# A change to a kernel

A Trainium2 kernel in raw Bass. Each change is traced through the code before it is run; then its result is given, and at the end why.

## The inputs

From the reference program:

~~~python
kernel_name = 'mk_seq_preln_d2_jaxref_r4_1acac3'
~~~

The reference program's inputs, by name, type and shape:

~~~text
L0_attn_x: float32 [4, 2048, 256]
L0_attn_ln1_w: float32 [256]
L0_attn_mu_r: float32 [256]
L0_attn_mu_k: float32 [256]
L0_attn_mu_v: float32 [256]
L0_attn_mu_w: float32 [256]
L0_attn_mu_g: float32 [256]
L0_attn_Wr: float32 [256, 256]
L0_attn_Wk: float32 [256, 256]
L0_attn_Wv: float32 [256, 256]
L0_attn_Wg: float32 [256, 256]
L0_attn_Wo: float32 [256, 256]
L0_attn_w0: float32 [256]
L0_attn_wA: float32 [256, 64]
L0_attn_wB: float32 [64, 256]
L0_attn_u: float32 [16, 16]
L0_attn_gn_w: float32 [16, 16]
L0_attn_gn_b: float32 [16, 16]
L0_attn_ln2_w: float32 [256]
L0_attn_ffn_w1: float32 [256, 1024]
L0_attn_ffn_w2: float32 [1024, 256]
L0_ffn_shared_up: float32 [2, 128, 256]
L0_ffn_shared_down: float32 [2, 256, 128]
L0_ffn_routed_up: float32 [16, 128, 256]
L0_ffn_routed_down: float32 [16, 256, 128]
L0_ffn_router_w: float32 [16, 256]
L1_attn_W_in: float32 [1024, 256]
L1_attn_W_conv: float32 [512, 1, 4]
L1_attn_b_conv: float32 [512]
L1_attn_W_x: float32 [32, 512]
L1_attn_W_dt: float32 [512, 512]
L1_attn_b_dt: float32 [512]
L1_attn_W_out: float32 [256, 512]
L1_attn_A_log: float32 [512, 16]
L1_attn_D: float32 [512]
L1_ffn_router_w0: float32 [256, 32]
L1_ffn_wg0: float32 [32, 256, 128]
L1_ffn_wu0: float32 [32, 256, 128]
L1_ffn_wd0: float32 [32, 128, 256]
L1_ffn_router_w1: float32 [256, 32]
L1_ffn_wg1: float32 [32, 256, 128]
L1_ffn_wu1: float32 [32, 256, 128]
L1_ffn_wd1: float32 [32, 128, 256]
~~~

## The kernel

This version passes the check below. Parts that the changes do not touch are left out, as marked.

~~~python
from contextlib import ExitStack
import concourse.bass as bass
from concourse import mybir
P = 128
ALU = mybir.AluOpType
ACT = mybir.ActivationFunctionType
F32 = mybir.dt.float32
EPS_LN = 1e-5
EPS_RMS = 1e-6
EPS_GN = 1e-5
LANE_STEP = 8192
A_COLS = ("mu_r", "mu_k", "mu_v", "mu_w", "mu_g", "ln1_w", "ln2_w", "w0", "u")
A_COLS_BY_VALUE = ("gn_w", "gn_b")
class Mark:
    def __init__(self, lane, ordinal, body):
        self.lane, self.ordinal, self.body = lane, ordinal, body
class Lane:
    def __init__(self, nc, engine, name, stack):
        self.engine = engine
        self.sem = stack.enter_context(nc.semaphore(name))
        self.pause = stack.enter_context(nc.semaphore(name + "_pause"))
        self.base, self.count, self.waited, self.body, self.last = 0, 0, {}, 0, None
    def begin(self, base, body):
        self.base, self.count, self.waited, self.body = base, 0, {}, body
    def mark(self, instruction):
        self.count += 1
        instruction.then_inc(self.sem, 1)
        self.last = Mark(self, self.count, self.body)
        return self.last
    def after(self, *marks):
        for m in marks:
            if m is None or m.body != self.body or self.waited.get(m.lane, 0) >= m.ordinal:
                continue
            self.waited[m.lane] = m.ordinal
            self.engine.wait_ge(m.lane.sem, m.lane.base + m.ordinal)
    def after_alone(self, *marks):
        self.after(*marks)
        self.engine.sem_inc(self.pause, 1)
    def finish(self):
        assert self.count < LANE_STEP
        if self.count:
            self.engine.wait_ge(self.sem, self.base + self.count)
        self.engine.sem_inc(self.sem, LANE_STEP - self.count)
class Lanes:
    def __init__(self, nc, phase, stack):
        self.pe = Lane(nc, nc.tensor, f"{phase}_pe", stack)
        self.act = Lane(nc, nc.scalar, f"{phase}_act", stack)
        self.dve = Lane(nc, nc.vector, f"{phase}_dve", stack)
        self.pool = Lane(nc, nc.gpsimd, f"{phase}_pool", stack)
        self.sp = Lane(nc, nc.sync, f"{phase}_sp", stack)
        self.all = [self.pe, self.act, self.dve, self.pool, self.sp]
        self.bodies = 0
    def begin(self, index):
        self.bodies += 1
        for lane in self.all:
            lane.begin(index * LANE_STEP + 1, self.bodies)
        for lane in self.all:
            for other in self.all:
                if other is not lane:
                    lane.engine.wait_ge(other.sem, other.base)
        self.sp.engine.sem_inc(self.sp.pause, 1)
    def prime(self):
        for lane in self.all:
            lane.engine.sem_inc(lane.sem, 1)
    def finish(self):
        for lane in self.all:
            lane.finish()
    def so_far(self):
        return [lane.last for lane in self.all if lane.last is not None]
class Banks:
    def __init__(self, tensor, first, count):
        self.tensor, self.first, self.count, self.turn = tensor, first, count, 0
        self.freed = [None] * count
    def begin(self):
        self.turn, self.freed = 0, [None] * self.count
    def take(self, lane):
        i = self.turn % self.count
        self.turn += 1
        assert self.freed[i] != "held"
        lane.after(self.freed[i])
        self.freed[i] = "held"
        return i, self.tensor[:, self.first + i, :]
    def claim(self, lane):
        while all(f == "held" for f in self.freed):
            yield
        while self.freed[self.turn % self.count] == "held":
            self.turn += 1
        return self.take(lane)
class Shared:
    def __init__(self, tensor):
        self.tensor, self.readers = tensor, []
    def claim(self, *lanes):
        for lane in lanes:
            lane.after(*self.readers)
        self.readers = []
class Background:
    def __init__(self, *streams):
        self.streams = [[rate, 0.0, list(stages)] for rate, stages in streams]
    def pull(self):
        for stream in self.streams:
            stream[1] += stream[0]
            while stream[1] >= 1 and stream[2]:
                stream[1] -= 1
                self.advance(stream[2])
            stream[1] = min(stream[1], 1.0)
    @staticmethod
    def advance(stages):
        try:
            next(stages[0])
        except StopIteration:
            stages.pop(0)
    def advance_all(self):
        for _, _, stages in self.streams:
            if stages:
                self.advance(stages)
    def drain(self, until=lambda: False):
        while any(stages for _, _, stages in self.streams) and not until():
            self.advance_all()
def abreast(*stages):
    stages = list(stages)
    while stages:
        for stage in list(stages):
            try:
                next(stage)
            except StopIteration:
                stages.remove(stage)
            yield
def load(nc, sem, pairs):
    for dst, src in pairs:
        nc.sync.dma_start(dst, src).then_inc(sem, 16)
    return 16 * len(pairs)
class Columns:
    sent = 0
def matmuls(nc, out, pairs):
    for n, (lhsT, rhs) in enumerate(pairs):
        Columns.sent += 2 * max(P, out.shape[1])
        last = nc.tensor.matmul(out, lhsT, rhs, start=(n == 0), stop=(n == len(pairs) - 1))
    return last
def layer0_phase(nc, psum, consts, I, L, sems, x_in, x_out, second_layer):
    C, D, H, DK, LORA, F = 512, 256, 16, 16, 64, 1024
    E, SH, TOP = 16, 2, 4
    KB, TL, HP, FB = D // P, C // P, P // DK, F // P
    NCH = x_in.shape[0] * x_in.shape[1] // C
    HALF = C // 2
    with ExitStack() as st, ExitStack() as scanning:
        sb = lambda name, shape, dt=F32: st.enter_context(nc.sbuf_tensor("a_" + name, shape, dt))
        brief = lambda name, shape, dt=F32: scanning.enter_context(nc.sbuf_tensor("a_" + name, shape, dt, side="right"))
        sem = lambda name: sems.enter_context(nc.semaphore("a_" + name))
        pe, act, dve, pool, sp = L.pe, L.act, L.dve, L.pool, L.sp
        s_load, s_mid, s_late, s_xa, s_vout, s_gout = sem("load"), sem("mid"), sem("late"), sem("xa"), sem("vout"), sem("gout")
        s_xb, s_store = ([sem(f"{n}{i}") for i in range(2)] for n in ("xb", "store"))
        W = {n: brief(n, [P, KB, D]) for n in ("Wr", "Wk", "Wv", "Wg")}
        W["Wo"] = sb("Wo", [P, KB, D])
        wA, wB = brief("wA", [P, KB, LORA]), brief("wB", [LORA, D])
        w1, w2 = sb("w1", [P, KB, F]), sb("w2", [P, FB, D])
        W_up, W_down = sb("W_up", [P, SH + E, KB, P]), sb("W_down", [P, SH + E, D])
        W_router = sb("W_router", [P, KB, E])
        same_head, of_head, to_value = sb("same_head", [P, P]), sb("of_head", [P, P]), sb("to_value", [P, DK // 4, 32])
        centre = sb("centre", [P, P])
        chunk_mask = sb("chunk_mask", [P, NCH + 1])
        names = A_COLS + A_COLS_BY_VALUE
        col_pack = sb("cols", [P, len(names), KB])
        cols = {n: col_pack[:, i, :] for i, n in enumerate(names)}
        ident, neghalf = consts["ident"], consts["neghalf"]
        rk = [brief(f"rk{i}", [P, 2, KB, C]) for i in range(2)]
        rv = [brief("rv0", [P, KB, C]), sb("rv1", [P, KB, C])]
        decay = [brief(f"decay{i}", [P, KB, C + 1]) for i in range(2)]
        gate = [brief("gate0", [P, KB, C]), sb("gate1", [P, KB, C])]
        NV, NS, NP = 6, 4, 6
        kv, S, prod = brief("kv", [P, NV, C + 1]), brief("S", [P, NS, C + 1]), brief("prod", [P, NP, C])
        v_rows = nc.dram_tensor("v_rows", (2, D, C), F32).ap()
        s_vrep = [sem(f"vrep{i}") for i in range(NV)]
        carry = sb("carry", [P, KB * DK])
        o, sq = sb("o", [P, KB, C]), sb("sq", [P, C])
        xa = sb("xa", [P, TL, D])
        x1 = xa
        xb = [sb(f"xb{i}", [P, TL, D]) for i in range(2)]
        ha, hb_ = brief("ha", [P, TL, D]), sb("hb", [P, TL, D])
        hT, xx = brief("hT", [P, KB, C + 1]), ha[:, :, :].rearrange("p t d -> p (t d)").rearrange("p (k c) -> p k c", k=KB)
        xm = [brief(f"xm{i}", [P, KB, C]) for i in range(2)]
        xT = [sb(f"xT{i}", [P, KB, C]) for i in range(2)]
        NHE, NHF, NG = 4, 2, 3
        hid_e, hid_f = sb("hid_e", [P, NHE, C]), sb("hid_f", [P, NHF, C])
        lora = sb("lora", [LORA, C])
        gates, gT = sb("gates", [P, TL, E]), lora[0:E, :]
        g_rows = nc.dram_tensor("g_rows", (2, E, C), F32).ap()
        g_rep, s_grep = sb("g_rep", [P, NG, C]), [sem(f"grep{i}") for i in range(NG)]
        small = lambda n: [sb(f"{n}{i}", [P, TL]) for i in range(3)]
        stats, mv = ([sb(f"{n}{i}", [P, TL, w]) for i in range(3)] for n, w in (("stats", 6), ("mv", 2)))
        rstd, shift, ms = small("rstd"), small("shift"), small("ms")
        ln_rstd, ln_shift = small("ln_rstd"), small("ln_shift")
        roots = sb("roots", [P, 2 * TL])
        ssq, eps_gn, eps_rms = sb("ssq", [P, TL]), consts["eps"], sb("eps_rms", [P, 1])
        R = {n: sb("router_" + n, w) for n, w in (("peak", [P, TL]), ("total", [P, TL]), ("prob", [P, TL, E]), ("best", [P, TL, 8]), ("chosen", [P, TL, E]))}
        L.prime()
        chunks_in = x_in.rearrange("b (c t p) d -> p (b c) t d", p=P, t=TL)
        nc.sync.dma_start(xa[:, :, :], chunks_in[:, 0, :, :]).then_inc(s_xa, 16)
        loaded_first = load(nc, s_load, [(ident[:, :], I["ident"]), (col_pack[:, :, :], I["a_cols"]), (chunk_mask[:, :], I["chunk_mask"])])
        loaded_mid = load(nc, s_mid, [(wA[:, :, :], I["a_wA"]), (wB[:, :], I["L0_attn_wB"])] + [(W[n][:, :, :], I["a_" + n]) for n in ("Wk", "Wr", "Wv", "Wg")] +
                          [(of_head[:, :], I["of_head"]), (to_value[:, :, :], I["to_value"]), (same_head[:, :], I["same_head"])])
        loaded_late = load(nc, s_late, [(W["Wo"][:, :, :], I["a_Wo"]), (w1[:, :, :], I["a_w1"]), (w2[:, :, :], I["a_w2"]),
                                        (W_up[:, :, :, :], I["b_up"]), (W_down[:, :, :], I["b_down"]), (W_router[:, :, :], I["b_router"])])
        L.begin(0)
        dve.mark(nc.vector.memset(neghalf[:, :], -0.5))
        dve.mark(nc.vector.memset(eps_gn[:, :], EPS_GN))
        m_set = dve.mark(nc.vector.memset(eps_rms[:, :], EPS_RMS))
        assert EPS_GN == EPS_LN
        dve.mark(nc.vector.memset(carry[:, :], 0.0))
        dve.mark(nc.vector.memset(hT[:, :, C], 0.0))
        dve.mark(nc.vector.memset(kv[:, :, 0], 0.0))
        for i in range(2):
            m_first = dve.mark(nc.vector.memset(decay[i][:, :, 0], 1.0))
        dve.engine.wait_ge(s_load, loaded_first)
        dve.after(m_first)
        dve.mark(nc.vector.tensor_scalar(col_pack[:, len(A_COLS):, :], col_pack[:, len(A_COLS):, :], 0.5, None, ALU.mult))
        for lane in (act, pool):
            lane.after(m_set)
        for lane in (act, pe):
            lane.engine.wait_ge(s_load, loaded_first)
        chunk_of = lambda view, c: view[:, c, :, :]
        chunks_out = x_out.rearrange("(c t p) d -> p c t d", p=P, t=TL)
        OB, EB, FD, G = 0, Banks(psum, 2, 2), Banks(psum, 4, 1), Banks(psum, 5, 3)
        flat = lambda ap: ap.rearrange("p a b -> p (a b)")
        m_done, in_small, now, ends = {}, [], [0], []
        def is_done(*names):
            return all(n in m_done for n in names)
        def rest(steps):
            until = now[0] + steps
            for _ in range(3 * steps):
                if now[0] >= until:
                    break
                yield
# ... lines 233 to 248 left out
        def log_root(v, square, eps, m):
            nc.scalar.preload_act_table_set("natural_log_exp_and_others")
            act.after(m)
            m = act.mark(nc.scalar.activation(v[:, :], square, ACT.Ln, bias=eps[:, 0:1]))
            act.after(m)
            return act.mark(nc.scalar.activation(v[:, :], v[:, :], ACT.Exp, scale=-0.5))
        def shifted(i, scale, m):
            dve.after(m)
            return dve.mark(nc.vector.scalar_tensor_tensor(out=shift[i][:, :], in0=mv[i][:, :, 0], scalar=-1.0, in1=scale, op0=ALU.mult, op1=ALU.mult))
        def scaled(dst, src, scale, bias):
            for t in range(TL):
                if t == TL // 2:
                    yield
                if bias is None:
                    m = act.mark(nc.scalar.activation(dst[:, t, :], src[:, t, :], ACT.Copy, scale=scale[:, t:t + 1]))
                else:
                    m = act.mark(nc.scalar.activation(dst[:, t, :], src[:, t, :], ACT.Identity, scale=scale[:, t:t + 1], bias=bias[:, t:t + 1]))
            return m
        def transposed(src, dst, m_src, scale=None):
            marks = []
            for kb in range(KB):
                i, bank = yield from G.claim(pe)
                pe.after(m_src)
                for t in range(TL):
                    m = nc.tensor.transpose(bank[:, t * P:(t + 1) * P], src[:, t, kb * P:(kb + 1) * P], ident[:, :])
                Columns.sent += TL * P
                m = pe.mark(m)
                yield
# ... lines 277 to 284 left out
        def load_xa(c):
            sp.after(m_done.get(("xa free", c - 1)), *(m_done["x1 free", c - 3] if c >= 3 else []))
            nc.sync.dma_start(xa[:, :, :], chunk_of(chunks_in, c)).then_inc(s_xa, 16)
        def load_xb(c):
            slot = c % 2
            if c >= 2:
                sp.engine.wait_ge(s_store[slot], 16 * (c // 2))
            nc.sync.dma_start(xb[slot][:, :, :], chunk_of(chunks_in, c)).then_inc(s_xb[slot], 16)
        def before(c):
# ... lines 294 to 311 left out
            act.after(m_halo)
            marks = yield from transposed(ha, lambda kb: hT[:, kb, 1:C + 1], m, lambda kb: cols["ln1_w"][:, kb:kb + 1])
            yield
            m_xx = []
            for kb in range(KB):
                dve.after(*marks)
                m_xx.append(dve.mark(nc.vector.tensor_tensor(xx[:, kb, :], hT[:, kb, 0:C], hT[:, kb, 1:C + 1], ALU.subtract)))
            xm_free = [m_done.get(("xm free", c - 1, i)) for i in range(2)]
            def mixed(n, mu):
                buf = xm[n % 2]
                dve.after(xm_free[n % 2])
                for kb in range(KB):
                    dve.after(m_xx[kb])
                    m = dve.mark(nc.vector.scalar_tensor_tensor(out=buf[:, kb, :], in0=xx[:, kb, :], scalar=cols[mu][:, kb:kb + 1],
                                                                in1=hT[:, kb, 1:C + 1], op0=ALU.mult, op1=ALU.add))
                return buf, m
            def project(n, mu, w, dst, free):
                buf, m_x = mixed(n, mu)
                yield
                for ob in range(KB):
                    i, bank = yield from G.claim(pe)
                    pe.after(m_x)
                    m = xm_free[n % 2] = pe.mark(matmuls(nc, bank, [(w[:, kb, ob * P:(ob + 1) * P], buf[:, kb, :]) for kb in range(KB)]))
                    yield
                    act.after(m, *free)
                    m = G.freed[i] = act.mark(nc.scalar.copy(dst[:, ob, :], bank))
                return m
            while c >= 2 and not is_done(("scanned", c - 2)):
                yield
            scanned = m_done.get(("scanned", c - 2), [])
            buf, m = mixed(0, "mu_w")
            yield
            while in_small:
                yield
            in_small.append("lora")
            i, bank = yield from G.claim(pe)
            if c == 0:
                pe.engine.wait_ge(s_mid, loaded_mid)
                dve.engine.wait_ge(s_mid, loaded_mid)
                m_done["centre"] = dve.mark(nc.vector.tensor_tensor(centre[:, :], ident[:, :], same_head[:, :], ALU.subtract))
            pe.after(m)
            m = xm_free[0] = pe.mark(matmuls(nc, bank[0:LORA, :], [(wA[:, kb, :], buf[:, kb, :]) for kb in range(KB)]))
            yield
            act.after(m)
            if m_done.get("stored gates", 0):
                act.engine.wait_ge(s_gout, 16 * m_done["stored gates"])
            m_lora = G.freed[i] = act.mark(nc.scalar.activation(lora[:, :], bank[0:LORA, :], ACT.Tanh))
            yield
            products = []
            for ob in range(KB):
                i, bank = yield from G.claim(pe)
                pe.after(m_lora)
                m = m_done["lora free"] = pe.mark(matmuls(nc, bank, [(wB[:, ob * P:(ob + 1) * P], lora[:, :])]))
                products.append((i, bank, m))
            yield
            for ob, (i, bank, m) in enumerate(products):
                act.after(m, *scanned)
                m = G.freed[i] = act.mark(nc.scalar.activation(decay[slot][:, ob, 1:C + 1], bank, ACT.Exp, bias=cols["w0"][:, ob:ob + 1]))
                act.after(m)
                m_decay = act.mark(nc.scalar.activation(decay[slot][:, ob, 1:C + 1], decay[slot][:, ob, 1:C + 1], ACT.Exp, scale=-1.0))
            in_small.clear()
            yield
            m_k = yield from project(1, "mu_k", W["Wk"], kT, scanned)
            m_r = yield from project(2, "mu_r", W["Wr"], rT, scanned)
            yield from rest(2)
            ruk = xm[1]
            dve.after(m_r, m_k, xm_free[1])
            for kb in range(KB):
                m_ruk = dve.mark(nc.vector.scalar_tensor_tensor(out=ruk[:, kb, :], in0=rT[:, kb, :], scalar=cols["u"][:, kb:kb + 1],
                                                                in1=kT[:, kb, :], op0=ALU.mult, op1=ALU.mult))
            while c >= 2 and not is_done(("normed", c - 2, 1)):
                yield
            normed = [m_done.get(("normed", c - 2, kb)) for kb in range(KB)]
            xm_free[1] = m_ruk
            buf, m_x = mixed(4, "mu_v")
            yield
            for ob in range(KB):
                i, bank = yield from G.claim(pe)
                pe.after(m_x)
                m = xm_free[0] = pe.mark(matmuls(nc, bank, [(W["Wv"][:, kb, ob * P:(ob + 1) * P], buf[:, kb, :]) for kb in range(KB)]))
                yield
                act.after(m, *normed)
                m_v = G.freed[i] = act.mark(nc.scalar.copy(vT[:, ob, :], bank))
            yield
            sp.after(m_v)
            nc.sync.dma_start(v_rows[slot].rearrange("(k p) t -> p k t", p=P), vT[:, :, :]).then_inc(s_vout, 16)
            m_done["stored", c] = True
            if c == 0:
                m_done["ready", c] = [m_k, m_r, m_decay]
            buf, m_x = mixed(6, "mu_g")
            m_done["mixed", c] = m_x
            yield
            for ob in range(KB):
                i, bank = yield from G.claim(pe)
                pe.after(m_x)
                m = xm_free[0] = pe.mark(matmuls(nc, bank, [(W["Wg"][:, kb, ob * P:(ob + 1) * P], buf[:, kb, :]) for kb in range(KB)]))
                yield
                act.after(m, *normed)
                m = act.mark(nc.scalar.activation(gate[slot][:, ob, :], bank, ACT.Tanh, scale=0.5))
                yield from rest(1)
                dve.after(m)
                m = G.freed[i] = dve.mark(nc.vector.scalar_tensor_tensor(out=gate[slot][:, ob, :], in0=gate[slot][:, ob, :], scalar=1.0, in1=bank,
                                                                         op0=ALU.add, op1=ALU.mult))
                m_done["gate", c, ob] = m
            for kb in range(KB):
                i, bank = yield from G.claim(pe)
                pe.after(m_ruk)
                m = xm_free[1] = pe.mark(matmuls(nc, bank, [(of_head[:, :], ruk[:, kb, :])]))
                yield from rest(1)
                dve.after(m, m_v)
# ... lines 422 to 424 left out
            for i in range(2):
                m_done["xm free", c, i] = xm_free[i]
            m_done["ready", c] = [m_k, m_r, m_decay]
        def head_norm(c, kb):
# ... lines 429 to 450 left out
            act.after(m)
            m = G.freed[i] = act.mark(nc.scalar.activation(sqk, bank, ACT.Ln, bias=eps_gn[:, 0:1]))
            act.after(m)
            m = act.mark(nc.scalar.activation(sqk, sqk, ACT.Exp, scale=-0.5))
            yield from rest(1)
            dve.after(m, m_even)
            m = m_done["o free bank", c, kb] = dve.mark(nc.vector.scalar_tensor_tensor(out=ok, in0=psum[:, OB + kb, :], scalar=cols["gn_w"][:, kb:kb + 1],
                                                                                       in1=sqk, op0=ALU.mult, op1=ALU.mult))
            dve.after(m, m_done["gate", c, kb])
            m = dve.mark(nc.vector.scalar_tensor_tensor(out=ok, in0=ok, scalar=cols["gn_b"][:, kb:kb + 1], in1=gate[slot][:, kb, :], op0=ALU.add, op1=ALU.mult))
            m_done["normed", c, kb] = m
        def attention_out(c):
# ... lines 463 to 470 left out
            yield from rest(1)
            products = []
            for half in range(2):
                i, bank = yield from G.claim(pe)
                pe.after(m_done["normed", c, 0], m_done["normed", c, 1])
                for t in range(2):
                    at = (2 * half + t) * P
                    m = matmuls(nc, bank[:, t * D:(t + 1) * D], [(o[:, kb, at:at + P], W["Wo"][:, kb, :]) for kb in range(KB)])
                products.append((i, bank, pe.mark(m)))
                if half == 1:
                    m_done["o free", c] = products[half][2]
                yield
            while c + 2 < NCH and not is_done(("xa free", c + 2)):
# ... lines 484 to 488 left out
            m_added = []
            for half, (i, bank, m) in enumerate(products):
                dve.after(m, m_x1)
                part = flat(x1[:, 2 * half:2 * half + 2, :])
                m = G.freed[i] = dve.mark(nc.vector.tensor_tensor(part, part, bank, ALU.add))
                m_added.append(m)
# ... lines 495 to 514 left out
            h2T = xT[slot]
            marks = yield from transposed(hb_, lambda kb: h2T[:, kb, :], m, lambda kb: cols["ln2_w"][:, kb:kb + 1])
            m_done["hb free", c] = marks[-1]
            m_done["h2T", c] = marks
        def feed_forward(c):
            slot = c % 2
            marks, h2T = m_done["h2T", c], xT[slot]
            hid = {}
            for half in range(2):
                for f in range(FB // 2 + 1):
                    if f < FB // 2:
                        i, bank = yield from G.claim(pe)
                        pe.after(*marks)
                        for s in range(2):
                            at = (2 * f + s) * P
                            m = matmuls(nc, bank[:, s * HALF:(s + 1) * HALF], [(w1[:, kb, at:at + P], h2T[:, kb, half * HALF:(half + 1) * HALF]) for kb in range(KB)])
                        m = pe.mark(m)
                        if half == 1 and f == FB // 2 - 1:
                            m_done["h2T free", c] = m
                    yield
# ... lines 535 to 538 left out
                    if f > 0:
                        r = (f - 1) % NHF
                        pe.after(hid[r])
                        for s in range(2):
                            for t in range(2):
                                first, final = f == 1 and s == 0 and t == 0, f == FB // 2 and s == 1 and t == 1
                                m_down = nc.tensor.matmul(sums[:, t * D:(t + 1) * D], hid_f[:, r, s * HALF + t * P:s * HALF + (t + 1) * P], w2[:, 2 * (f - 1) + s, :],
                                                          start=first, stop=final, skip_group_check=True)
                        Columns.sent += 8 * D
                        m_down = m_done["hid_f free", r] = pe.mark(m_down)
                    yield
                    if f < FB // 2:
                        r = f % NHF
                        act.after(m, m_done.get(("hid_f free", r)))
                        hid[r] = G.freed[i] = act.mark(nc.scalar.activation(hid_f[:, r, :], bank, ACT.Gelu))
                ends.append(feed_forward_out(c, half, j, sums, m_down))
        def feed_forward_out(c, half, j, sums, m_down):
            yield from rest(1)
            dve.after(m_down, m_done["summed x", c])
            part = flat(xb[c % 2][:, 2 * half:2 * half + 2, :])
            FD.freed[j] = m_done["mid", c, half] = dve.mark(nc.vector.tensor_tensor(part, part, sums, ALU.add))
        def expert_inputs(c):
            slot = c % 2
# ... lines 562 to 590 left out
            act.after(m)
            m = act.mark(nc.scalar.activation(prob[:, :, :], prob[:, :, :], ACT.Exp))
            yield from rest(1)
            dve.after(m, m_done.get(("gates free", c - 1)))
# ... lines 595 to 613 left out
            for t in range(TL):
                m = nc.tensor.transpose(bank[0:E, t * P:(t + 1) * P], gates[:, t, :], ident[:, :])
            m = m_done["gates free", c] = pe.mark(m)
            yield
            while in_small:
                yield
            act.after(m, m_done.get("lora free"))
            if c >= 1:
                act.engine.wait_ge(s_gout, 16 * c)
# ... lines 623 to 629 left out
            for k in range(NG):
                fetch_gate(c, k)
            m_done["gates", c] = True
        def fetch_gate(c, e):
            if e == 0:
                sp.engine.wait_ge(s_gout, 16 * c + 16)
            n = c * E + e
            sp.after(m_done.get(("gate used", n - NG)))
            nc.sync.dma_start(g_rep[:, n % NG, :], g_rows[c % 2, e:e + 1, :].rearrange("a t -> (a t)").partition_broadcast(P)).then_inc(s_grep[n % NG], 16)
        def experts(c):
# ... lines 640 to 644 left out
            NE = SH + E
            for e in range(NE + 3):
# ... lines 647 to 652 left out
                if q >= 0:
# ... lines 654 to 659 left out
                    for t in range(TL):
                        m_down = nc.tensor.matmul(banks[t // 2][1][:, (t % 2) * D:(t % 2 + 1) * D], hid_e[:, r, t * P:(t + 1) * P], W_down[:, q, :],
                                                  start=(q == 0 and t % 2 == 0), stop=(q == NE - 1 and t % 2 == 1), skip_group_check=True)
                    Columns.sent += 8 * D
                    m_down = m_done["hid_e free", r] = pe.mark(m_down)
                yield
# ... lines 666 to 683 left out
        def experts_out(c, banks, m_down):
            slot = c % 2
            xb_ = xb[slot]
            yield from rest(2)
            dve.after(m_down, m_done["read x", c])
            for half, (i, bank) in enumerate(banks):
                part = flat(xb_[:, 2 * half:2 * half + 2, :])
                m = EB.freed[i] = dve.mark(nc.vector.tensor_tensor(part, part, bank, ALU.add))
            yield
            sp.after(m)
            nc.sync.dma_start(chunk_of(chunks_out, c), xb_[:, :, :]).then_inc(s_store[slot], 16)
            m_done["out", c] = True
        def block_work(expert_chunk, ff_chunk):
            work = experts(expert_chunk) if expert_chunk is not None else iter(())
            more, fed = True, ff_chunk is None
            while more or not fed:
                if not fed and is_done(("h2T", ff_chunk)):
                    yield from feed_forward(ff_chunk)
                    fed = True
                if more:
                    more = next(work, "end") != "end"
                yield
        steps = KB * DK
        CHAIN_RATE, BEFORE_RATE, NORM_RATE, LEAD = 3, 1.3, 1.5, 3
        PACE = 4800
# ... lines 709 to 715 left out
            def fetch_channel(g, s, c):
                hb, v = divmod(s, DK)
                sp.after(m_scan.get(g - NV))
                at = hb * P + 32 * (v % 4) + 8 * (v // 4)
                rows = v_rows[c % 2, at:at + HP, :]
                nc.sync.dma_start(kv[:, g % NV, 1:C + 1], rows.unsqueeze(1).broadcast_to([HP, DK, C])).then_inc(s_vrep[g % NV], 16)
# ... lines 722 to 798 left out
        def stages(c):
            def prepare():
                main, chain, inputs, ahead = [], [], [], [first] if c == 0 else []
                if c >= 1:
                    main.append(block_work(c - 2 if c >= 2 else None, c - 1))
                    chain.append(attention_out(c - 1))
                    inputs.append(expert_inputs(c - 1))
                if c + 1 < NCH:
                    ahead.append(before(c + 1))
                return main, chain, inputs, ahead, [head_norm(c, 0)]
            return prepare
# ... lines 810 to 820 left out
        def wait_stored(engine, chunks=None):
            for slot in range(2):
                engine.wait_ge(s_store[slot], 16 * (NCH // 2 if chunks is None else len(range(slot, chunks, 2))))
# ... lines 824 to 826 left out
def layer1_phase(nc, psum, consts, I, L, sems, Z, route_of, x_in, x_out):
    C, D, E, N, KC = 512, 256, 512, 16, 4
    KB, EB, TL, NCH = D // P, E // P, C // P, x_in.shape[0] // C
    PER_SEQ = 4
    NE, GR, TOP, EX = Z.ne, Z.GROUPS, Z.TOP, Z.EXPERTS
    AX = mybir.AxisListType.X
    with ExitStack() as st, ExitStack() as early:
        sb = lambda name, shape, dt=F32: st.enter_context(nc.sbuf_tensor("c_" + name, shape, dt))
        soon = lambda name, shape, dt=F32: early.enter_context(nc.sbuf_tensor("c_" + name, shape, dt, side="right"))
        sem = lambda name: sems.enter_context(nc.semaphore("c_" + name))
        pe, act, dve, pool, sp = L.pe, L.act, L.dve, L.pool, L.sp
        s_load, s_rest, s_xa, s_xb, s_store, s_bout = (sem(n) for n in ("load", "rest", "xa", "xb", "store", "bout"))
# ... lines 839 to 844 left out
        W_B = soon("W_B", [P, EB, N])
        col_pack = soon("cols", [P, EB, N + KC + 3])
        A = col_pack[:, :, 0:N]
# ... lines 848 to 854 left out
        B = tmp[0:N, 1, :]
        norm[0] = small(soon, 0)
        NB = 4
        b_rows = nc.dram_tensor("b_rows", (2, N, C), F32).ap()
        s_brep = [sem(f"brep{i}") for i in range(N // NB)]
        s_sorted = [sem(f"sorted{i}") for i in range(2)]
        NR, NX, DA, ND = 8, 6, 3, 3
# ... lines 862 to 865 left out
        G, YB = Banks(psum, 0, 3), 6
        G.freed = [*bank_marks, "held"]
        per_chunk = 16 * TL * Z.picks
        m_done = {}
        def is_done(*names):
            return all(n in m_done for n in names)
        LAG, POOL_LAG, GAP, SIZES_FROM = 2, 5, 6, 38
        def pause(n):
            for _ in range(n):
                yield
        def normalise(src, dst, buf, m_src, m_free):
            stats, mv, rstd, shift = (buf[n] for n in ("stats", "mv", "rstd", "shift"))
            dve.after(*m_src)
# ... lines 879 to 916 left out
        def load_xa(c):
            sp.after(m_done.get(("xa free", c - 1)))
            nc.sync.dma_start(xa[:, :, :], chunk_of(chunks_in, c)).then_inc(s_xa, 16)
        def load_xb(c):
            if c >= 1:
                sp.engine.wait_ge(s_store, c * 16)
                sp.after(m_done["xb free", c - 1])
            nc.sync.dma_start(xb[:, :, :], chunk_of(chunks_in, c)).then_inc(s_xb, 16)
# ... lines 925 to 946 left out
        def prepare(c):
            dve.engine.wait_ge(s_xa, c * 16 + 16)
            m = yield from normalise(xa, xa, norm[0], (), ())
            yield
            marks = yield from transposed(xa, xT, KB, m, [m_done.get(("xT free", c - 1))])
            m_done["xa free", c] = marks[-1]
            if c + 1 < NCH:
                load_xa(c + 1)
            m_done["xT", c] = marks
# ... lines 956 to 1073 left out
        def staggered(stages, gap):
            running, k = [], 0
            while stages or running:
                if stages and k % gap == 0:
                    running.append(stages.pop(0))
                k += 1
                for stage in list(running):
                    if next(stage, "end") == "end":
                        running.remove(stage)
                yield
# ... lines 1084 to 1211 left out
        AFTER_RATE, MAIN_RATE, SORT_RATE, AHEAD = 1.2, 0.8, 0.4, 2
        def fetch_rows(c, k, m):
            if k == 0:
                sp.engine.wait_ge(s_bout, c * 16 + 16)
            sp.after(m)
            nc.sync.dma_start(Brep[:, k * NB:(k + 1) * NB, :], b_rows[c % 2, k * NB:(k + 1) * NB, :].partition_broadcast(P)).then_inc(s_brep[k], 16)
# ... lines 1218 to 1222 left out
            def begin_sizes(c):
                if not is_done(("sizes", c)):
                    m_done["sizes", c] = True
                    due.append(sizes(c))
                    if c + 1 < NCH:
                        next_in.append(prepare(c + 1))
# ... lines 1229 to 1309 left out
        G.freed[2] = last_bank
# ... lines 1311 to 1322 left out
        R = router_buffers(nc, st, "c", GR, EX, TOP)
# ... lines 1324 to 1337 left out
        route.scanned = scanned_out
def router(nc, L, G, xT, W_router, R, iota, weights, groups, experts, top, lag=1):
    TL, KB = 4, 2
    NE = groups * experts
# ... lines 1342 to 1344 left out
    i, bank = yield from G.claim(pe)
# ... lines 1346 to 1380 left out
    dve.mark(nc.vector.scalar_tensor_tensor(out=weights, in0=best[:, :, 0:top], scalar=0.5, in1=per_total.unsqueeze(2).broadcast_to([P, rows, top]), op0=ALU.mult, op1=ALU.mult))
# ... lines 1382 to 1387 left out
def router_buffers(nc, st, name, groups, experts, top):
    rows = 4 * groups
    shapes = {"peak": [P, rows], "total": [P, rows], "prob": [P, rows, experts], "best": [P, rows, 8], "index_f": [P, rows, top],
              "onehot": [P, rows, top, experts], "chosen": [P, rows, experts]}
    R = {n: st.enter_context(nc.sbuf_tensor(f"{name}_{n}", s, F32)) for n, s in shapes.items()}
    R["mv"] = st.enter_context(nc.sbuf_tensor(f"{name}_router_mv", [P, 4, 2], F32))
    R["rstd"] = st.enter_context(nc.sbuf_tensor(f"{name}_router_rstd", [P, 4], F32))
    R["index"] = st.enter_context(nc.sbuf_tensor(f"{name}_index", [P, rows, 8], mybir.dt.uint32))
    return R
class SortedExperts:
    GROUPS, EXPERTS, TOP, SLOTS = 2, 32, 2, 128
# ... lines 1399 to 1401 left out
        self.tiles = tokens * self.TOP // self.SLOTS + self.EXPERTS
# ... lines 1403 to 1411 left out
class Route:
    def __init__(self, nc, st, tokens, sorted_rows):
        Z = self.sizes = SortedExperts(tokens)
        self.sorted_rows = sorted_rows
        sb = lambda name, shape, dt=F32: st.enter_context(nc.sbuf_tensor("route_" + name, shape, dt))
        self.weights = sb("weights", [P, tokens // P, Z.picks])
        self.room, self.to_annex = sb("room", [P, Z.ne]), sb("to_annex", [P, Z.ne])
        self.xn = [sb(f"xn{i}", [P, 4, Z.width]) for i in range(2)]
        self.to_row = sb("to_row", [P, 2, 4, Z.picks], mybir.dt.int32)
        self.ahead = sb("ahead", [P, 5, Z.ne])
        self.tri, self.ones = sb("tri", [P, P]), sb("ones", [P, P])
def sorted_experts_phase(nc, psum, consts, I, L, sems, route, x_in, results, out):
    Z = route.sizes
    C, D = 512, 256
    KB, TL, TT = D // P, C // P, x_in.shape[0] // P
    PK, NE, E, TOP, GR, SL = Z.picks, Z.ne, Z.EXPERTS, Z.TOP, Z.GROUPS, Z.SLOTS
    NCH, NT = TT // TL, Z.tiles
    I32 = mybir.dt.int32
    WE = (KB + 1) * 2 * P
    weights, ones, before, ident = route.weights, route.ones, route.ahead[:, TL, :], consts["ident"]
    NX, NY, N3, NID, AHEAD = 8, 6, 4, 16, 6
    BLOCK = 4
    with ExitStack() as st:
        sb = lambda name, shape, dt=F32: st.enter_context(nc.sbuf_tensor("d_" + name, shape, dt))
        sem = lambda name: sems.enter_context(nc.semaphore("d_" + name))
        pe, act, dve, pool, sp = L.pe, L.act, L.dve, L.pool, L.sp
        s_load, s_out = sem("load"), sem("out")
# ... lines 1439 to 1441 left out
        LATE = 8
        PLACES = 2 * E - LATE
        w = st.enter_context(nc.sbuf_tensor("d_w", [P, PLACES * WE], F32, side="right"))
        UNIT = 2 * TOP * D
        units = TT // 2
        SECOND, LATER = (PLACES - E) * WE, (PLACES - LATE) * WE
        acc = w[:, LATER - TT * D:LATER].rearrange("p (t d) -> p t d", d=D)
        BEFORE = LATER - TT * D
# ... lines 1450 to 1457 left out
        counts, free, whole = sb("counts", [NE, 1]), sb("free", [NE, 1]), sb("whole", [NE, 1], I32)
# ... lines 1459 to 1463 left out
        def passing(rows, width):
            scratch[0] += width
            return w[0:rows, scratch[0] - width:scratch[0]]
        plan, of_f, pad_f = passing(NE, NE + NT + GR), passing(1, 2 * GR * NT), passing(1, NE)
        unused, aside, turn, late = (passing(1, GR * NT) for _ in range(4))
        PITCH, ROOM, ANNEX, ANNEXES, ZEROS = (n // SL for n in (Z.pitch, Z.room, Z.annex, Z.annexes, Z.zeros))
        one_row = passing(1, NT)
        to_end, tile_no, in_group = plan[:, 0:NE], plan[:, NE:NE + NT], plan[:, NE + NT:]
        def fetch_weights(g, n):
            at = (PLACES - 2 - (g * E + 2 * n) % PLACES) * WE
            block = w[:, at:at + 2 * WE].rearrange("p (e k) -> p e k", e=2)
            nc.sync.dma_start(block, I["d_experts"][2 * n + g * E:2 * n + g * E + 2].rearrange("e p k -> p e k")).then_inc(s_w[2 * n // BLOCK], 16)
        sp.after(*route.scanned)
        EARLY = 6
# ... lines 1478 to 1569 left out
        TB, GU, HT, DN = (Banks(psum, i, 2) for i in (0, 2, 4, 6))
        m_T, m_xT, m_up, m_h, m_hT, m_hx, m_dn, m_y, m_to = ({} for _ in range(9))
        at_row, at_w, at_pad = {}, {}, {}
        def numbers(table, at, engine, last):
            return nc.values_load_multi_w_load_instructions(table[0:1, at:at + 4], engines=[engine], min_val=0, max_val=last,
                                                            skip_runtime_bounds_check_because="the plan is clamped on the chip")[1]
        padded = lambda block: 16 * (BLOCK + (block % (E // BLOCK) == 0))
        def pad(block):
            g = block * BLOCK // E
            if block * BLOCK % E == 0:
                nc.sync.dma_start(tiles_of[g][ZEROS], zeros[:, :]).then_inc(s_pad[block], 16)
            for row in numbers(of_pad, block * BLOCK, nc.sync.engine, Z.rows - SL):
                nc.sync.dma_start(route.sorted_rows[g][bass.ds(row, SL), :], zeros[:, :]).then_inc(s_pad[block], 16)
        def fetch_rows(j):
            if j % BLOCK == 0 and j % NT < E:
                block = (j // NT * E + j % NT) // BLOCK
                sp.engine.wait_ge(s_pad[block], padded(block))
            if j % 4 == 0:
                for k, v in enumerate(numbers(of_tile, (j // NT * 2 + 1) * NT + j % NT, nc.sync.engine, Z.rows // SL - 1)):
                    at_row[j + k] = v
            sp.after(m_T.get(j - NX), m_to.get(j - NX))
            nc.sync.dma_start(xs[:, j % NX, :], row_of(j, at_row.pop(j))).then_inc(s_x[j % NX], 16)
        def scatter(j):
            pool.after_alone(m_y[j], m_to[j])
            nc.gpsimd.indirect_dma_start(out=results[j // NT], in_=ys[:, j % NY, :], in_offset=None,
                                         out_offset=bass.IndirectOffsetOnAxis(ap=to_row[:, j % NID:j % NID + 1], axis=0),
                                         bounds_check=Z.results + NID * P - 1).then_inc(s_y[j % NY], 16)
        def fetch_sums(c):
            sp.after(m_dn[NT - 1])
            nc.sync.dma_start(acc[:, c * TL:(c + 1) * TL, :], chunk_of(x_in, c)).then_inc(s_acc[c], 16)
        m_used = {}
        def fetch_results(g, u):
            if u == 0:
                sp.after(m_dn[(g + 1) * NT - 1])
                for slot in range(NY):
                    sp.engine.wait_ge(s_y[slot], 16 * len(range(slot, (g + 1) * NT, NY)))
            n = (NG0, NG1)[g]
            sp.after(m_used.get((g, u - n, TOP - 1)))
            nc.sync.dma_start(got[u % n], results_of[g][:, u, :, :, :]).then_inc(s_got[u % n], 16)
        def got_before(i):
            return len(range(i, units, NG0)) if i < NG0 else 0
        def add_results(g, u, k):
            i = u % (NG0, NG1)[g]
            if k == 0:
                dve.engine.wait_ge(s_got[i], 16 * (u // (NG0, NG1)[g] + 1 + (got_before(i) if g else 0)))
                if g == 0 and u % 2 == 0:
                    dve.engine.wait_ge(s_acc[u // 2], 16)
            dve.after(m_used.get((g, u, k - 1)))
            for t in range(2):
                m = dve.mark(nc.vector.scalar_tensor_tensor(out=acc[:, 2 * u + t, :], in0=got[i][:, t, k, :], scalar=weights[:, 2 * u + t, g * TOP + k:g * TOP + k + 1],
                                                            in1=acc[:, 2 * u + t, :], op0=ALU.mult, op1=ALU.add))
            m_used[g, u, k] = m
        sp.after(m_plan, m_pad, m_zeros)
        pe.after(m_plan)
        PADS = 3
        for block in range(PADS):
            pad(block)
        for slot in range(2):
# ... lines 1628 to 1735 left out
def build(nc, I, out):
    with ExitStack() as st:
        T, D = out.shape[0] * out.shape[1], out.shape[2]
        consts = {"ident": st.enter_context(nc.sbuf_tensor("ident", [P, P], F32)),
                  "eps": st.enter_context(nc.sbuf_tensor("eps", [P, 1], F32)),
                  "neghalf": st.enter_context(nc.sbuf_tensor("neghalf", [P, 8], F32))}
        psum = st.enter_context(nc.psum_tensor("psum", [P, 8, 512], F32))
        x2, x3 = (nc.dram_tensor(n, (T, D), F32).ap() for n in ("x2", "x3"))
        sorted_rows = [nc.dram_tensor(f"sorted_rows{g}", (SortedExperts(T).rows, SortedExperts(T).width), F32).ap() for g in range(SortedExperts.GROUPS)]
        results = [nc.dram_tensor(f"results{g}", (SortedExperts(T).results + 16 * P, D), F32).ap() for g in range(SortedExperts.GROUPS)]
        L, sems = Lanes(nc, "all", st), st
        routes = []
        def route_of():
            routes.append(Route(nc, st, T, sorted_rows))
            return routes[0]
# ... lines 1751 to 1756 left out
def next_or_end(stages, value):
    try:
        stages.send(value)
    except StopIteration:
        return True
    return False
def shape_constants():
# ... lines 1764 to 1766 left out
    mask = np.tile((np.arange(chunks + 1) % per_seq != 0)[None, :], (P, 1))
    tokens, per_group = 4 * 2048, 32
    Z = SortedExperts(tokens)
    e, tiles = np.arange(Z.ne), np.arange(Z.tiles)
    same_group = e[:, None] // per_group == e[None, :] // per_group
    room = np.tile(np.arange(per_group) * Z.pitch, Z.GROUPS)[None, :]
    plan = [same_group & (e[:, None] <= e[None, :]), np.tile(tiles, (Z.ne, 1)), e[:, None] // per_group == np.arange(Z.GROUPS)[None, :]]
# ... lines 1774 to 1777 left out
    return {"same_head": (p[:, None] % 8 == p[None, :] % 8).astype(np.float32) / dk, "to_value": to_value,
            "of_head": (h[:, None] == p[None, :] % 8).astype(np.float32),
            "tri": (p[:, None] < p[None, :]).astype(np.float32), "d_plan": np.concatenate([a.astype(np.float32) for a in plan], axis=1),
            "d_room": np.tile(room, (P, 1)).astype(np.float32), "d_aside_row": (p[:, None] + P * np.arange(16)[None, :]).astype(np.float32),
            "token_row": (Z.TOP * (p[:, None] + P * np.arange(4)[None, :])).astype(np.float32),
            "iota": np.tile(np.arange(32, dtype=np.float32), (P, 1)), "ident": np.eye(P, dtype=np.float32),
            "chunk_mask": mask.astype(np.float32)}
def value_order():
    import numpy as np
    p = np.arange(P)
    rows = (p % 8) * 16 + (p % 32) // 8 * 4 + p // 32
    return np.concatenate([rows, rows + P])
def by_rows(w):
    return w.reshape(-1, P, w.shape[-1]).transpose(1, 0, 2)
# ... lines 1792 to 1799 left out
    cols = [i["L0_attn_" + n].reshape(-1) for n in A_COLS] + [i["L0_attn_" + n].reshape(-1)[order] for n in A_COLS_BY_VALUE]
# ... lines 1801 to 1822 left out
def kernel(**inputs):
# ... lines 1824 to 1830 left out
    for name, a in list(layouts(inputs).items()) + list(shape_constants().items()):
        a = _np.ascontiguousarray(a)
        arrays[f"in_{name}"] = a
        aps[name] = nc.dram_tensor(f"in_{name}", a.shape, _mybir.dt.from_np(a.dtype), kind="ExternalInput").ap()
    out = nc.dram_tensor("out_x", inputs["L0_attn_x"].shape, _mybir.dt.float32, kind="ExternalOutput").ap()
# ... lines 1836 to 1839 left out
~~~

## The check

Each version is built for the chip and then run in the instruction-level simulator with its race detector on. The run must end, and the outputs must be finite and agree with the reference within bounds. A version can fail by a data race, a semaphore race, a deadlock, NaN or inf, wrong values, a read of memory that it has not written, or a refusal by the build. The simulator fills memory that was never written with NaN and refuses most reads of bytes that still belong to an earlier tile.

## Change 1, to the kernel above

~~~diff
--- before.py
+++ after.py
@@ -151,7 +151,7 @@
         s_xb, s_store = ([sem(f"{n}{i}") for i in range(2)] for n in ("xb", "store"))
         W = {n: brief(n, [P, KB, D]) for n in ("Wr", "Wk", "Wv", "Wg")}
         W["Wo"] = sb("Wo", [P, KB, D])
-        wA, wB = brief("wA", [P, KB, LORA]), brief("wB", [LORA, D])
+        wA, wB = brief("wA", [P, KB, LORA]), brief("wB", [2 * LORA, D])
         w1, w2 = sb("w1", [P, KB, F]), sb("w2", [P, FB, D])
         W_up, W_down = sb("W_up", [P, SH + E, KB, P]), sb("W_down", [P, SH + E, D])
         W_router = sb("W_router", [P, KB, E])
@@ -181,7 +181,8 @@
         xT = [sb(f"xT{i}", [P, KB, C]) for i in range(2)]
         NHE, NHF, NG = 4, 2, 3
         hid_e, hid_f = sb("hid_e", [P, NHE, C]), sb("hid_f", [P, NHF, C])
-        lora = sb("lora", [LORA, C])
+        CH = C // 2
+        lora = sb("lora", [2 * LORA, C])
         gates, gT = sb("gates", [P, TL, E]), lora[0:E, :]
         g_rows = nc.dram_tensor("g_rows", (2, E, C), F32).ap()
         g_rep, s_grep = sb("g_rep", [P, NG, C]), [sem(f"grep{i}") for i in range(NG)]
@@ -196,7 +197,7 @@
         chunks_in = x_in.rearrange("b (c t p) d -> p (b c) t d", p=P, t=TL)
         nc.sync.dma_start(xa[:, :, :], chunks_in[:, 0, :, :]).then_inc(s_xa, 16)
         loaded_first = load(nc, s_load, [(ident[:, :], I["ident"]), (col_pack[:, :, :], I["a_cols"]), (chunk_mask[:, :], I["chunk_mask"])])
-        loaded_mid = load(nc, s_mid, [(wA[:, :, :], I["a_wA"]), (wB[:, :], I["L0_attn_wB"])] + [(W[n][:, :, :], I["a_" + n]) for n in ("Wk", "Wr", "Wv", "Wg")] +
+        loaded_mid = load(nc, s_mid, [(wA[:, :, :], I["a_wA"]), (wB[0:LORA, :], I["L0_attn_wB"]), (wB[LORA:, :], I["L0_attn_wB"])] + [(W[n][:, :, :], I["a_" + n]) for n in ("Wk", "Wr", "Wv", "Wg")] +
                           [(of_head[:, :], I["of_head"]), (to_value[:, :, :], I["to_value"]), (same_head[:, :], I["same_head"])])
         loaded_late = load(nc, s_late, [(W["Wo"][:, :, :], I["a_Wo"]), (w1[:, :, :], I["a_w1"]), (w2[:, :, :], I["a_w2"]),
                                         (W_up[:, :, :, :], I["b_up"]), (W_down[:, :, :], I["b_down"]), (W_router[:, :, :], I["b_router"])])
@@ -350,21 +351,31 @@
                 dve.engine.wait_ge(s_mid, loaded_mid)
                 m_done["centre"] = dve.mark(nc.vector.tensor_tensor(centre[:, :], ident[:, :], same_head[:, :], ALU.subtract))
             pe.after(m)
-            m = xm_free[0] = pe.mark(matmuls(nc, bank[0:LORA, :], [(wA[:, kb, :], buf[:, kb, :]) for kb in range(KB)]))
+            for kb in range(KB):
+                for half in range(2):
+                    m = nc.tensor.matmul(bank[half * LORA:(half + 1) * LORA, 0:CH], wA[:, kb, :], buf[:, kb, half * CH:(half + 1) * CH],
+                                         start=(kb == 0), stop=(kb == KB - 1), skip_group_check=True)
+                Columns.sent += 2 * CH
+            m = xm_free[0] = pe.mark(m)
             yield
             act.after(m)
             if m_done.get("stored gates", 0):
                 act.engine.wait_ge(s_gout, 16 * m_done["stored gates"])
-            m_lora = G.freed[i] = act.mark(nc.scalar.activation(lora[:, :], bank[0:LORA, :], ACT.Tanh))
+            m_lora = G.freed[i] = act.mark(nc.scalar.activation(lora[:, 0:CH], bank[:, 0:CH], ACT.Tanh))
             yield
             products = []
             for ob in range(KB):
                 i, bank = yield from G.claim(pe)
-                pe.after(m_lora)
-                m = m_done["lora free"] = pe.mark(matmuls(nc, bank, [(wB[:, ob * P:(ob + 1) * P], lora[:, :])]))
-                products.append((i, bank, m))
-            yield
-            for ob, (i, bank, m) in enumerate(products):
+                products.append((i, bank))
+            pe.after(m_lora)
+            for ob, half in ((0, 0), (1, 1), (1, 0), (0, 1)):
+                m = nc.tensor.matmul(products[ob][1][:, half * CH:(half + 1) * CH], wB[half * LORA:(half + 1) * LORA, ob * P:(ob + 1) * P],
+                                     lora[half * LORA:(half + 1) * LORA, 0:CH], start=True, stop=True, skip_group_check=True)
+            Columns.sent += 2 * C
+            m = m_lora_free = m_done["lora free"] = pe.mark(m)
+            yield
+            for ob, (i, bank) in enumerate(products):
+                m = m_lora_free
                 act.after(m, *scanned)
                 m = G.freed[i] = act.mark(nc.scalar.activation(decay[slot][:, ob, 1:C + 1], bank, ACT.Exp, bias=cols["w0"][:, ob:ob + 1]))
                 act.after(m)
~~~

### Trace

1. The hunks, in the diff's order.
   - `wB` grows from `[LORA, D]` to `[2 * LORA, D]`, so from 64 to 128 partitions.
   - `CH = C // 2` = 256 is new. `lora` grows from 64 to 128 partitions of 512 columns.
   - The `s_mid` list loads `I["L0_attn_wB"]` twice, into `wB[0:LORA, :]` and `wB[LORA:, :]`.
   - In `before(c)` the first LoRA product becomes four matmuls. They write `bank[0:64, 0:256]` and `bank[64:128, 0:256]` of one G bank. Tanh now writes `lora[:, 0:CH]`.
   - Both product banks are claimed before any matmul. Four matmuls with K=64 then write quarters of the work in the order `((0, 0), (1, 1), (1, 0), (0, 1))`, with one mark on the last.

2. Is there room? A tensor with fewer than 128 partitions still reserves its bytes on all partitions. `wB` therefore stays at 1024 bytes per partition and `lora` at 2048, so there is no growth.

3. Are the new bytes of `wB` written before the read? The two loads fill partitions 0..63 and 64..127. `load` returns `16 * len(pairs)`, so `loaded_mid` rises by 16 with the extra DMA. At c = 0, `pe.engine.wait_ge(s_mid, loaded_mid)` precedes the first use of `wA` and `wB`. It waits for the full total, so no partial DMA count can pass it.

4. First product, by hand:
   - kb=0, half=0: out `bank[0:64, 0:256]`, start.
   - kb=0, half=1: out `bank[64:128, 0:256]`, start.
   - kb=1, half=0: same output as the first, stop.
   - kb=1, half=1: same output as the second, stop.

   Does the second start wipe the first group's bits? The Trainium skill's PSUM page puts the zero region at the 2 KiB bank times the quadrants written. Half 0 writes quadrants 0 and 1, and half 1 writes quadrants 2 and 3, so the groups are independent. All four use K=128, so they share the full row span and differ only in column tile, which may share a bank. `buf[:, kb, 256:512]` goes to partitions 64..127, so tokens 256..511 land there. The values are right.

5. Tanh reads `bank[:, 0:CH]`. Every partition and column of it was written in step 4. `act.after(m)` waits for the last of the four, and matmuls complete in program order, so the mark covers the first three.

6. Is `lora` free when Tanh rewrites it? The gate transpose copy lives in `lora[0:E, :]`, and the DMA that reads it is waited for by the kept `s_gout` line. The previous chunk's second product read `lora` on the PE. `act.after(m, *scanned)` in that chunk made ACT wait for the last such matmul, since `m = m_lora_free`. Later gate writes wait on `m_done.get("lora free")`, which is the same final mark. These uses are ordered.

7. Can claiming both banks first deadlock? `G = Banks(psum, 5, 3)` has three banks. The first product's bank gets its `freed` mark at Tanh, before the two claims. The old loop also held both banks before any evacuation, so the number held at once is unchanged. `take` still issues `lane.after(self.freed[i])` for each bank.

8. Are the operands of the second product legal? For half=1, `wB[64:128, ...]` and `lora[64:128, 0:256]` both start at partition 64 with K=64, a permitted row position. For half=0 both start at 0. Each output is `[128, 256]` fp32, which is 1 KiB inside one bank.

9. Are its values right? Each output quarter is a single matmul with start=True. A later start on the same bank clears bits, not data, and nothing accumulates afterwards. `products[0]` receives columns 0:256 from half 0 and 256:512 from half 1, and `products[1]` likewise. The exponent therefore reads complete banks.

10. What separates the four matmuls on the PE? Written as (row tile, bank), the stream is:
    - (rows 0..63, P0)
    - (rows 64..127, P1)
    - (rows 0..63, P1)
    - (rows 64..127, P0)

    No wait stands between them: `pe.after(m_lora)` comes once, before the loop, and the only mark follows it. The Trainium skill's TensorE page says matmuls in distinct row groups run concurrently, with starts about 4 ns apart. It keeps starts and ends in program order, but that is not exclusive execution.

11. Does the chosen order keep banks apart? The first pair uses different banks. The third matmul can enter rows 0..63 once the first has left them. The second, on rows 64..127, started slightly after the first and can still be writing P1. The third writes P1 as well, at columns 0:256 against the second's 256:512, on all four quadrants. The fourth then writes P0 from rows 64..127, with no wait after the first matmul's write of P0 either.

12. Do disjoint columns excuse this? The PSUM page says that different row tiles may not access one bank at the same time, and that software must synchronise them. Two such writes into one bank × quadrant raise the collision error, measured at four or more fp32 columns per matmul. Here there are 256. In-order completion suffices for the consumer's semaphore but does not close this overlap. `skip_group_check=True` by its name concerns accumulation groups and orders nothing. The finding is an unordered pair of PE writes into one PSUM bank, for both product banks, in every chunk from c = 0.

13. Remaining places: `m_done["lora free"]` and `G.freed` are still set for both banks, and `xm_free[0]` takes the mark after all four reads of `buf`. The omitted lines of `gates` and `before` are not needed for the finding.

14. Weighing: space, loads, values, accumulation bits and bank claims close. The row-tile order does not close, and it is reached in the first chunk. The remaining doubt is whether the race detector models row tiles or treats the PE queue as serial, in which case everything else would pass. The forecast is a PSUM bank conflict between (1, 1) and (1, 0).

Verdict before the run: it fails with a data race (chance of passing: 30 in 100).

### Result

The version failed with a data race.

~~~text
PsumBankConflict: PSUM bank conflict (core 0): PE WRITE(psum) and the earlier PE WRITE(psum) both use PSUM bank 6, partitions 0-31, and nothing orders them: the earlier instruction is PE instruction #14 and engine PE is only synchronized with PE instructions through #12. PSUM collision: two Tensor Engine matmuls from different row tiles (stationary operands at SBUF partitions 64 and 0, tiling mode 64x128) write the same PSUM bank quadrant (partitions 0-127 and 0-127) without ordering. The PE array runs different row tiles of one tiling mode concurrently; on trn2 this is NRT error 1004 (PSUM_COLLISION) at 4 or more fp32 columns per matmul and silently wrong sums at 1-2 columns.
Prior Instruction I-171 :  PE Matmult out=[dt.float32@psum_set+3328:[[4096, 128], [1, 256]]] in=[dt.float32@a_lora_set+32768:[[512, 64], [1, 256]], dt.float32@a_wB_set+16512:[[256, 64], [1, 128]]] start_tensor_calc=True stop_tensor_calc=True tile_size=(64, 128) tile_position=(64, 0) 
Current Instruction I-172 :  PE Matmult out=[dt.float32@psum_set+3072:[[4096, 128], [1, 256]]] in=[dt.float32@a_lora_set:[[512, 64], [1, 256]], dt.float32@a_wB_set+128:[[256, 64], [1, 128]]] start_tensor_calc=True stop_tensor_calc=True tile_size=(64, 128) tile_position=(0, 0) 
~~~

## Trying a fix

Steps 10 to 12 found it: I-171 is matmul (1, 1), rows 64, and I-172 is (1, 0), rows 0, both in bank 6. Matmul (0, 1) would meet (0, 0) likewise. The second pair needs a completion wait on the first pair.

~~~diff
--- before.py
+++ after.py
@@ -368,10 +368,13 @@
                 i, bank = yield from G.claim(pe)
                 products.append((i, bank))
-            pe.after(m_lora)
-            for ob, half in ((0, 0), (1, 1), (1, 0), (0, 1)):
-                m = nc.tensor.matmul(products[ob][1][:, half * CH:(half + 1) * CH], wB[half * LORA:(half + 1) * LORA, ob * P:(ob + 1) * P],
-                                     lora[half * LORA:(half + 1) * LORA, 0:CH], start=True, stop=True, skip_group_check=True)
+            m = m_lora
+            for pair in (((0, 0), (1, 1)), ((1, 0), (0, 1))):
+                pe.after(m)
+                for ob, half in pair:
+                    m = nc.tensor.matmul(products[ob][1][:, half * CH:(half + 1) * CH], wB[half * LORA:(half + 1) * LORA, ob * P:(ob + 1) * P],
+                                         lora[half * LORA:(half + 1) * LORA, 0:CH], start=True, stop=True, skip_group_check=True)
+                m = pe.mark(m)
             Columns.sent += 2 * C
-            m = m_lora_free = m_done["lora free"] = pe.mark(m)
+            m_lora_free = m_done["lora free"] = m
             yield
             for ob, (i, bank) in enumerate(products):
~~~

The first pair's last matmul now raises the PE semaphore, and PE waits for it before the second pair. In-order completion covers (0, 0) too, so both bank meetings are ordered, while each pair still uses two row tiles in different banks. The extra mark adds one PE count per chunk, and LANE_STEP should leave room. The remaining risk is a fault in the first product or later that this one hid. Chance of passing: 88 in 100.

The patched version passed the check.

The run confirms that the second pair's wait on the first pair's mark closes the race, and nothing else then failed; the patched version was not run on a chip. This cures the fault: the PE's completion order lets that one wait cover both product banks. Both row tiles and the 256-column halves stay. Only the possible overlap between the first pair and the second is given up, and each pair can still overlap within itself.

## Why change 1 failed

The deciding rule is on the Trainium skill's PSUM page: two TensorE writes from different row tiles of one tiling mode into one bank × quadrant collide unless software orders them. Before the change both products read `wB` and `lora` from partition 0, so they shared one row tile, and each bank took a single matmul.

A chip would be harmed too: with 256 columns per matmul, the page gives error 1004. This kernel was not run on one.

The trace in hindsight. The forecast before the first run was right, and by the real cause. Steps 10 to 12 decided it, and they hold. Step 14 named the very pair that the message reports. The result settles step 14's doubt whether the checker models row tiles or treats the PE queue as serial: it models them. The other pair in step 11, (0, 0) and (0, 1), is not named by the message and stays likely; the patched version orders that pair too. The left-out lines that step 13 set aside were not needed for the finding.

To carry over. When a small-K matmul is split over row tiles, list for each one its row tile and its PSUM bank. Two row tiles of one tiling mode that write one bank × quadrant need a wait or an explicit drain between them or separate banks, whatever their columns or issue order.
